# A change to a kernel

A Trainium2 kernel in raw Bass. Each change is traced through the code before it is run; then its result is given, and at the end why.

## The inputs

From the reference program:

~~~python
kernel_name = 'mk_audio_tower_d2_tok_audfeat1024_r4_d2a8c1'
~~~

The reference program's inputs, by name, type and shape:

~~~text
x: float32 [8, 750, 128]
L0_tok_W: float32 [256, 256]
L0_tok_b: float32 [256]
L0_tok_gamma: float32 [256]
L0_tok_beta: float32 [256]
L0_attn_Wq: float32 [256, 1024]
L0_attn_Wk: float32 [256, 1024]
L0_attn_Wv: float32 [256, 1024]
L0_attn_Wo: float32 [1024, 256]
L0_attn_bo: float32 [256]
L0_ffn_router_w: float32 [256, 4]
L0_ffn_router_b: float32 [4]
L0_ffn_w1: float32 [4, 256, 1024]
L0_ffn_w3: float32 [4, 256, 1024]
L0_ffn_w2: float32 [4, 1024, 256]
L1_attn_phazor_real: float32 [256]
L1_attn_phazor_imag: float32 [256]
L1_attn_phazor_init_real: float32 [256]
L1_attn_phazor_init_imag: float32 [256]
L1_attn_last_conv_real: float32 [256]
L1_attn_last_conv_imag: float32 [256]
L1_ffn_w_gate: float32 [768, 256]
L1_ffn_w_up: float32 [768, 256]
L1_ffn_w_down: float32 [256, 768]
~~~

## The kernel

This version passes the check below. Parts that the changes do not touch are left out, as marked.

~~~python
from contextlib import ExitStack
import numpy as np
import concourse.bass as bass
from concourse import mybir
from concourse.alu_op_type import AluOpType as ALU
F32 = mybir.dt.float32
F32R = mybir.dt.float32r
BF16 = mybir.dt.bfloat16
ACT = mybir.ActivationFunctionType
AX_X = mybir.AxisListType.X
AX_XY = mybir.AxisListType.XY
P = 128
# ... lines 13 to 16 left out
TOKENS = BATCH * TOK
DIM = 256
HALVES = DIM // P
# ... lines 20 to 22 left out
EXPERTS, FFN = 4, 1024
# ... lines 24 to 137 left out
def tokenize(nc, psum, hid, patches_dram, w_dram, bias, loads, vec, decay, tables_dram, spent):
    ctx, sb, sem = scopes(nc, spent)
    with ctx:
        patch = sb("patch", [P, 2, TOKENS])
        w = sb("tok_w", [P, 2, DIM])
# ... lines 143 to 300 left out
def attention(nc, psum, norm, hid_dram, weights, a, ident, bo, x_slots, spent):
    ctx, sb, sem = scopes(nc, spent)
    with ctx:
# ... lines 304 to 357 left out
        with nc.Block() as block:
            @block.sync
            def _(sp):
# ... lines 361 to 364 left out
                for e in range(EXPERTS):
                    sp.dma_start(x_slots[e * CAPACITY:(e + 1) * CAPACITY, :], a["c_slots"]).then_inc(slots_cleared, 16)
# ... lines 367 to 691 left out
TILE_SLOTS = 384
BLOCKS = TILE_SLOTS // P
CAPACITY = -(-TOKENS // TILE_SLOTS) * TILE_SLOTS
EXPERT_TILES = (2 * TOKENS - EXPERTS) // TILE_SLOTS + EXPERTS
CHUNKS = FFN // P
CHUNK_COLS = 4 * P + DIM
ROW = DIM + EXPERTS + 4
GATES_AT, ID_AT = DIM, DIM + EXPERTS
ALL_TILES = BATCH * TILES
MOE_CONSTS = {"ties": EXPERTS * EXPERTS, "upto": EXPERTS * EXPERTS, "region": EXPERTS, "expert": EXPERTS,
              "fills": CAPACITY // TILE_SLOTS, "tile": EXPERT_TILES, "tile_row": EXPERT_TILES}
# ... lines 703 to 712 left out
def dispatch(nc, psum, hid, a, consts, ident, x_slots, h_rows, onehot, where, spent, made):
    ctx, sb, sem = scopes(nc, made)
    with ctx:
        h_tm = sb("h_tm", [P, ALL_TILES, DIM])
# ... lines 717 to 727 left out
        before = sb("before", [P, P], BF16)
# ... lines 729 to 740 left out
        slots = sb("slots", [P, 2, 2, T])
        slots_u = sb("slots_u", [P, 2, 2, T], mybir.dt.uint32)
        fill = sb("fill", [P, EXPERTS, CAPACITY // TILE_SLOTS])
# ... lines 744 to 761 left out
        with nc.Block() as block:
            @block.sync
            def _(sp):
# ... lines 765 to 769 left out
                sp.dma_start(h_rows[TOKENS:TOKENS + P, :], a["c_slots"][0:P, 0:DIM]).then_inc(stored, 16)
                for b in range(BATCH):
                    sp.wait_ge(h_kept, T * (b + 1))
                    many, few = token_rows(h_rows, b)
# ... lines 774 to 827 left out
            def _(act):
                def keep_h(t):
                    b, k, n, at = tile_of(t)
                    act.wait_ge(h_turned, t + 1)
                    act.activation(h_tm[0:n, t, :], psum[0:n, BANK_H + t % 2, 0:DIM], ACT.Copy).then_inc(h_kept, 1)
# ... lines 833 to 857 left out
            def _(dve):
# ... lines 859 to 868 left out
                def normalise(t):
# ... lines 870 to 872 left out
                    dve.tensor_scalar(rows[0:n, t, 0:DIM], h_tm[0:n, t, :], moments[0:n, t, 0:1], rstd[0:n, t:t + 1],
# ... lines 874 to 905 left out
                def place_rows(b):
# ... lines 907 to 910 left out
                    dve.tensor_reduce(slots[:, b % 2, 1, :], slot[:], AX_X, ALU.max)
                    link(dve.tensor_reduce(slot_sum[:], slot[:], AX_X, ALU.add))
                    link(dve.tensor_tensor(slots[:, b % 2, 0, :], slot_sum[:], slots[:, b % 2, 1, :], ALU.subtract))
                    if b >= 2:
                        dve.wait_ge(scattered[b % 2], 16 * 2 * T * (b // 2))
                    dve.tensor_copy(slots_u[:, b % 2, :, :], slots[:, b % 2, :, :]).then_inc(slots_made, 1)
                def tile_table():
                    link(dve.tensor_tensor(ends[:], base[:], const("region"), ALU.subtract))
                    fills = (P, EXPERTS, CAPACITY // TILE_SLOTS)
# ... lines 920 to 934 left out
                    link(dve.scalar_tensor_tensor(start_of[:], start_of[:], -float(TILE_SLOTS), const("tile_row"),
                                                  ALU.mult, ALU.add))
                    link(dve.tensor_scalar(place[:, 0, :], owner[:], float(EXPERTS - 1), None, ALU.min))
                    link(dve.scalar_tensor_tensor(place[:, 1, :], place[:, 0, :], float(CAPACITY), start_of[:],
                                                  ALU.mult, ALU.add))
                    link(dve.tensor_scalar(place[:, 1, :], place[:, 1, :], float(EXPERTS * CAPACITY - TILE_SLOTS), None,
# ... lines 941 to 948 left out
                dve.tensor_copy(rows[:, :, ID_AT:ID_AT + 1], ids[:].rearrange("p (t o) -> p t o", o=1))
# ... lines 950 to 978 left out
def expert_tiles(nc, psum, a, x_slots, h_rows, onehot, where, ident, early_loads, up_gate, down, spent, made):
    ctx, sb, sem = scopes(nc, made)
    with ctx:
        RAW, RING = 4, CHUNKS
        xin = sb("slot_rows", [P, 2, BLOCKS, ROW])
        xt = [sb(f"slots_{part}", [P, 2, 2, TILE_SLOTS], F32R) for part in ("high", "low")]
        raw = sb("expert_raw", [P, RAW, CHUNK_COLS])
        w = [sb(f"expert_w_{part}", [P, RING, CHUNK_COLS], F32R) for part in ("high", "low")]
        silu = sb("silu", [P, 2, TILE_SLOTS])
        act_f = sb("expert_act", [P, 2, TILE_SLOTS])
        act_hl = [sb(f"expert_act_{part}", [P, 2, TILE_SLOTS], F32R) for part in ("high", "low")]
        picked = sb("picked", [P, 2, BLOCKS, EXPERTS])
        gate = sb("gate", [P, 2, BLOCKS])
        ids = sb("slot_ids", [P, 2, BLOCKS])
        y = sb("slot_out", [P, 2, BLOCKS, DIM])
# ... lines 994 to 1005 left out
        def group_view(n):
# ... lines 1007 to 1009 left out
            off = at % DIM
            return wraw[:, at - off:at - off + GROUP * DIM].rearrange("p (k n) -> p k n", k=GROUP)[:, :, off:off + P]
# ... lines 1012 to 1020 left out
        (w_high, w_low, x_turned, x_high, x_low, up_made, silu_made, act_made, high_made, low_made, down_made, y_kept,
         picked_made, gate_made, ids_kept, added, loaded) = (
            sem(f"expert_{n}") for n in
            "w_high w_low x_turned x_high x_low up_made silu_made act_made high_made low_made down_made y_kept "
            "picked_made gate_made ids_kept added loaded".split())
        AHEAD, TURN_AT, TURNED_AT, KEEP_AT, GATE_AT, LOAD_AT, ADD_AT = 4, (2, 4), (3, 5), 1, 2, 6, (2, 4, 6)[:BLOCKS]
        with nc.Block() as block:
            @block.sync
            def _(sp):
                def load_weights(m):
                    name, n = (("L1_ffn_w_up", DIM), ("L1_ffn_w_gate", DIM), ("L1_ffn_w_down", QFFN))[m]
                    sp.dma_start(wraw[:, m * QCOLS:(m + 1) * QCOLS].rearrange("p (t n) -> p t n", n=n),
                                 a[name].rearrange("(t p) n -> p t n", p=P)).then_inc(wq_in[m], 16)
                def rows_of(i):
                    at = sp.value_load(where[0:1, 1, i:i + 1], min_val=0, max_val=EXPERTS * CAPACITY - TILE_SLOTS)
# ... lines 1036 to 1039 left out
                    sp.dma_start(xin[:, i % 2, :, :], x_slots[bass.ds(at, TILE_SLOTS), :]
# ... lines 1041 to 1058 left out
            def _(pe):
                def turn(i, c):
# ... lines 1061 to 1066 left out
                    for k in range(BLOCKS):
# ... lines 1068 to 1070 left out
                def up(g):
# ... lines 1072 to 1077 left out
                    for k in range(2):
                        for n, (hw, hx) in enumerate(three):
                            for c in range(2):
                                at = (2 * k + c) * P
                                last = pe.matmul(psum[:, 2 * k + g % 2, 0:TILE_SLOTS], w[hw][:, f, at:at + P],
                                                 xt[hx][:, i % 2, c, :], start=(n == c == 0), stop=(n == 2 and c == 1))
                    last.then_inc(up_made, 1)
                def down(g):
                    i, f = g // CHUNKS, g % CHUNKS
                    if f == 0 and i:
                        pe.wait_ge(y_kept, BLOCKS * i)
                    pe.wait_ge(low_made, g + 1)
                    for s in range(BLOCKS):
                        for n, (ha, hw) in enumerate(three):
                            last = pe.matmul(psum[:, BANK_DOWN + s, 0:DIM], act_hl[ha][:, g % 2, P * s:P * (s + 1)],
                                             w[hw][:, f, 4 * P:4 * P + DIM], start=(n == f == 0),
# ... lines 1094 to 1119 left out
            def turned(i, c):
                return psum[:, BANK_TURN, 0:TILE_SLOTS], [x[:, i % 2, c, :] for x in xt]
            @block.scalar
            def _(act):
# ... lines 1124 to 1129 left out
                def keep_out(i):
                    act.wait_ge(down_made, CHUNKS * (i + 1))
                    act.wait_ge(gate_made, i + 1)
                    if i >= 2:
                        act.wait_ge(added, 16 * BLOCKS * (i - 1))
                    act.activation(y[:, i % 2, 1, :], psum[:, BANK_DOWN + 1, 0:DIM], ACT.Copy,
# ... lines 1136 to 1142 left out
                for g in range(last_chunk):
# ... lines 1144 to 1147 left out
                    act.activation(silu[:, g % 2, :], psum[:, g % 2, 0:TILE_SLOTS], ACT.Silu).then_inc(silu_made, 1)
# ... lines 1149 to 1164 left out
            @block.vector
            def _(dve):
                def keep_low(i, c):
                    src, dst = turned(i, c)
                    dve.wait_ge(x_high, 2 * i + c + 1)
                    dve.tensor_tensor(dst[1], src, dst[0].bitcast(F32), ALU.subtract).then_inc(x_low, 1)
                def keep_out(i):
                    dve.wait_ge(down_made, CHUNKS * (i + 1))
                    dve.wait_ge(gate_made, i + 1)
                    if i >= 2:
                        dve.wait_ge(added, 16 * BLOCKS * (i - 1))
                    for s in range(0, BLOCKS, 2):
                        dve.tensor_scalar(y[:, i % 2, s, :], psum[:, BANK_DOWN + s, 0:DIM], gate[:, i % 2, s:s + 1], None,
                                          ALU.mult).then_inc(y_kept, 1)
                def gates(i):
                    dve.wait_ge(x_in[i % 2], 16 * (i // 2) + 16)
                    if i >= 2:
                        dve.wait_ge(y_kept, BLOCKS * (i - 1))
                        dve.wait_ge(added, 16 * BLOCKS * (i - 1))
                    dve.tensor_tensor(picked[:, i % 2, :, :], xin[:, i % 2, :, GATES_AT:GATES_AT + EXPERTS],
                                      onehot[:, i:i + 1, :].broadcast_to((P, BLOCKS, EXPERTS)),
                                      ALU.mult).then_inc(picked_made, 1)
                    dve.tensor_copy(ids[:, i % 2, :].rearrange("p (k o) -> p k o", o=1),
                                    xin[:, i % 2, :, ID_AT:ID_AT + 1]).then_inc(ids_kept, 1)
                    dve.wait_ge(picked_made, i + 1)
                    dve.tensor_reduce(gate[:, i % 2, :], picked[:, i % 2, :, :], AX_X, ALU.add).then_inc(gate_made, 1)
                done = [0]
                def link(ins):
                    done[0] += 1
                    ins.then_inc(wq_step, 1)
                    dve.wait_ge(wq_step, done[0])
                split = lambda n: group_view(n).rearrange("p k (b q) -> p k b q", q=QBLOCK)
                per_block = lambda x: x.rearrange("p k (b o) -> p k b o", o=1).broadcast_to((P, GROUP, P // QBLOCK, QBLOCK))
                def measure_weights(n):
                    u = n % 2
                    dve.wait_ge(wq_in[n // 4], 16)
                    link(dve.tensor_reduce(wscale[:, u, :, :], split(n), AX_X, ALU.max, apply_absolute_value=True))
                    link(dve.tensor_scalar(wscale[:, u, :, :], wscale[:, u, :, :], 1.0 / WEIGHT_MAX, TINY, ALU.mult, ALU.max))
                    link(dve.reciprocal(winv[:, u, :, :], wscale[:, u, :, :]))
                def round_weights(n):
                    u = n % 2
                    link(dve.tensor_tensor(split(n), split(n), per_block(winv[:, u, :, :]), ALU.mult))
                    link(dve.tensor_scalar(group_view(n), group_view(n), MAGIC, MAGIC, ALU.add, ALU.subtract))
                    dve.tensor_tensor(split(n), split(n), per_block(wscale[:, u, :, :]), ALU.mult).then_inc(wq_made, 1)
                keep_low(0, 0)
                keep_low(0, 1)
                for g in range(last_chunk):
                    i, f = g // CHUNKS, g % CHUNKS
                    dve.wait_ge(silu_made, g + 1)
                    if g >= 2:
                        dve.wait_ge(low_made, g - 1)
                    dve.tensor_tensor(act_f[:, g % 2, :], psum[:, 2 + g % 2, 0:TILE_SLOTS], silu[:, g % 2, :],
                                      ALU.mult).then_inc(act_made, 1)
                    if i and f == KEEP_AT:
                        keep_out(i - 1)
                    dve.wait_ge(high_made, g + 1)
                    dve.tensor_tensor(act_hl[1][:, g % 2, :], act_f[:, g % 2, :], act_hl[0][:, g % 2, :].bitcast(F32),
                                      ALU.subtract).then_inc(low_made, 1)
                    if f == GATE_AT:
                        gates(i)
                    if i + 1 < N and f in TURNED_AT:
                        keep_low(i + 1, TURNED_AT.index(f))
                    if f == MEASURE_AT and group_of(i, 0) is not None:
                        measure_weights(group_of(i, 0))
                    if f == ROUND_AT and group_of(i, 0) is not None:
                        round_weights(group_of(i, 0))
                    if f == WKEEP_AT and group_of(i, 1) is not None:
                        n = group_of(i, 1)
                        dve.wait_ge(wq_high, n + 1)
                        dve.tensor_tensor(group_dst(n, 1), psum[:, BANK_TURN, 0:GROUP * P].rearrange("p (k n) -> p k n", k=GROUP),
                                          group_dst(n, 0).bitcast(F32), ALU.subtract).then_inc(wq_low, 1)
                keep_out(N - 1)
            @block.gpsimd
            def _(pool):
                for s in spent:
                    pool.sem_clear(s)
                def split_low(g):
                    pool.wait_ge(w_high, g + 1)
                    pool.tensor_tensor(w[1][:, g % RING, :], raw[:, g % RAW, :], w[0][:, g % RING, :].bitcast(F32),
                                       ALU.subtract).then_inc(w_low, 1)
# ... lines 1245 to 1252 stand in the diff
                for g in range(AHEAD):
                    split_low(g)
                for g in range(last_chunk):
                    i, f = g // CHUNKS, g % CHUNKS
                    if g + AHEAD < last_chunk:
                        split_low(g + AHEAD)
                    if i and f in ADD_AT:
                        add(i - 1, ADD_AT.index(f))
                for s in range(BLOCKS):
                    add(N - 1, s)
                pool.wait_ge(added, 16 * BLOCKS * N)
def recurrence(nc, psum, norm, peaks, h_rows, late_rows, consts, ident, vec, decay, turn, feed, spent, made):
    ctx, sb, sem = scopes(nc, made)
    with ctx:
        T = TILES
        h = sb("late_h", [P, BATCH, T, DIM])
        x = sb("late_x", [P, 2, T, DIM])
        stats = sb("late_stats", [P, 2, T, 6])
        moments = sb("late_moments", [P, 2, T, 2])
        std = sb("late_std", [P, 2, T])
        rstd = sb("late_rstd", [P, 2, T])
        shift = sb("late_shift", [P, 2, T])
        xt = sb("late_xt", [P, 2, HALVES, TOK])
        fed = sb("fed", [P, 2, 2, HALVES, TOK])
        state = sb("state", [P, 2, 2, HALVES, TOK])
        minus = sb("minus_ident", [P, P])
        joined = sb("joined", [P, 2, T, DIM])
        y = sb("last_x", [P, 2, T, DIM])
        stats2 = sb("last_stats", [P, 2, T, 6])
        moments2 = sb("last_moments", [P, 2, T, 2])
        std2 = sb("last_std", [P, 2, T])
        rstd2 = sb("last_rstd", [P, 2, T])
        shift2 = sb("last_shift", [P, 2, T])
        lasts = (vec["L1_attn_last_conv_real"], vec["L1_attn_last_conv_imag"])
        h_in = [sem(f"rec_h_in{b}") for b in range(BATCH)]
        stored = [sem(f"rec_stored{u}") for u in range(2)]
        (summed, std_made, rstd_made, x_made, x_turned, xt_kept, fed_re, fed_im, scanned, turned_back, join_made, join_kept,
         summed2, std2_made, rstd2_made, y_made, y_turned, norm_kept, peak_made, step, prepared) = (
            sem(f"rec_{n}") for n in
            "summed std_made rstd_made x_made x_turned xt_kept fed_re fed_im scanned turned_back join_made join_kept "
            "summed2 std2_made rstd2_made y_made y_turned norm_kept peak_made step prepared".split())
        BANK_X, BANK_J, BANK_N = 0, 2, 6
        here = lambda b: 0 <= b < BATCH
        def join_bank(b, k):
            return psum[0:TILE_ROWS[k], BANK_J + 2 * (b % 2) + k // 2, DIM * (k % 2):DIM * (k % 2) + DIM]
        with nc.Block() as block:
            @block.sync
            def _(sp):
                for b in range(BATCH):
                    many, few = token_rows(h_rows, b)
                    sp.dma_start(h[:, b, 0:2, :], many).then_inc(h_in[b], 16)
                    sp.dma_start(h[0:TILE_ROWS[2], b, 2, :], few).then_inc(h_in[b], 16)
                for b in range(BATCH):
                    sp.wait_ge(join_kept, T * (b + 1))
                    many, few = token_rows(late_rows, b)
                    sp.dma_start(many, joined[:, b % 2, 0:2, :]).then_inc(stored[b % 2], 16)
                    sp.dma_start(few, joined[0:TILE_ROWS[2], b % 2, 2, :]).then_inc(stored[b % 2], 16)
                for u in range(2):
                    sp.wait_ge(stored[u], 16 * BATCH)
            @block.tensor
            def _(pe):
                def turn_x(b):
                    u = b % 2
                    pe.wait_ge(x_made, b + 1)
                    if b:
                        pe.wait_ge(xt_kept, b)
                    for c in range(HALVES):
                        for k in range(T):
                            n = TILE_ROWS[k]
                            last = pe.transpose(psum[:, BANK_X + c, P * k:P * k + n],
                                                x[0:n, u, k, P * c:P * (c + 1)], ident[0:n, 0:n])
                    last.then_inc(x_turned, 1)
                def join(b):
                    u = b % 2
                    if b >= 2:
                        pe.wait_ge(join_kept, T * (b - 1))
                    pe.wait_ge(turned_back, 2 * b + 2)
                    for k in range(T):
                        n, at = TILE_ROWS[k], join_bank(b, k)
                        for c in range(HALVES):
# ... lines 1333 to 1523 left out
QCOLS = QFFN * DIM // P
# ... lines 1525 to 1527 left out
def weight_groups(up_gate, down):
    groups = []
    for m in range(2):
        for c in range(HALVES):
            for g in range(0, QCHUNKS, GROUP):
                groups.append((m * QCOLS + g * DIM + c * P, DIM,
# ... lines 1534 to 1539 left out
def quantised_ffn(nc, psum, norm, up, peaks_x, a, consts, ident, up_gate, down, late_rows, out):
    ctx, sb, sem = scopes(nc)
    up_dram = nc.dram_tensor("up_spill", [P, QCHUNKS, TOKENS], F32, kind="Internal").ap()
    three = ((0, 0), (0, 1), (1, 0))
    with ctx:
# ... lines 1545 to 1547 left out
        areas = [sb(f"q_tokens_{part}", [P, HALVES * TOKENS], F32R) for part in ("high", "low")]
# ... lines 1549 to 1554 left out
        gate = sb("q_gate", [P, QCHUNKS, TOKENS])
# ... lines 1556 to 1559 left out
        late = sb("q_late", [P, 2, TILES, DIM])
# ... lines 1561 to 1566 left out
        order = [(BATCH - UPS + k) % BATCH for k in range(BATCH)]
# ... lines 1568 to 1581 left out
        with nc.Block() as block:
# ... lines 1583 to 1611 left out
            def _(pe):
# ... lines 1613 to 1629 left out
                def product(n):
# ... lines 1631 to 1634 left out
                    for t in range(TILES):
                        rows = TILE_ROWS[t]
                        for k, (hw, hx) in enumerate(three):
                            for c in range(QCHUNKS):
                                last = pe.matmul(psum[0:rows, TILES * u + t, 0:DIM],
# ... lines 1640 to 1722 left out
            def _(dve):
# ... lines 1724 to 1788 left out
                    dve.tensor_scalar(shared[:, n % 2, :, :], gate[:, :, tokens_of(n)], I_OUT, MAGIC,
                                      ALU.mult, ALU.add).then_inc(p_made, 1)
                def low_product(n):
                    dve.wait_ge(p_high, n + 1)
                    dve.scalar_tensor_tensor(prod_low[:, n % 2, :, :], shared[:, n % 2, :, :], MAGIC,
                                             prod_high[:, n % 2, :, :].bitcast(F32), ALU.subtract,
                                             ALU.subtract).then_inc(p_low, 1)
                def result(n):
                    u = n % 2
                    dve.wait_ge(late_in[u], 32 * (n // 2) + 32)
                    for t in range(TILES):
                        rows = TILE_ROWS[t]
                        dve.wait_ge(down_made, TILES * n + t + 1)
                        dve.scalar_tensor_tensor(late[0:rows, u, t, :], psum[0:rows, TILES * u + t, 0:DIM], S_OUT[0:rows, :],
                                                 late[0:rows, u, t, :], ALU.mult, ALU.add).then_inc(result_made, 1)
                dve.memset(one_row[:], 1.0).then_inc(prepared, 1)
                measure(STEP_X, peaks_x, S_X, I_X)
                rounded(0)
                for n in range(BATCH):
                    lower(n)
                    if n + 1 < BATCH:
                        rounded(n + 1)
                    if n:
                        gate_peak(n - 1)
                gate_peak(BATCH - 1)
                measure(STEP_GATE, peaks[:, GATE_, 0:BATCH], S_GATE, I_GATE, (peaked, BATCH))
                ready_gate(0)
                ready_gate(1)
                for m in range(UNITS + 1):
                    if m + 2 < UNITS:
                        ready_gate(m + 2)
                    if m:
                        ready_sig(m - 1)
                        up_peak(m - 1)
                    if m >= 3:
                        act_peak(m - 3)
                measure(STEP_UP, peaks[:, UP_, :], S_UP, I_UP, (peaked, BATCH + UNITS))
                act_peak(UNITS - 2)
                act_peak(UNITS - 1)
                measure(STEP_ACT, peaks[:, ACT_, :], S_ACT, I_ACT, (ranged, UNITS))
                link(dve.tensor_scalar(S_BOTH, S_ACT, S_UP, 1.0 / SIG_STEPS, ALU.mult, ALU.mult))
                for k in range(BATCH):
                    multiply(k)
                    out_peak(k)
                measure(STEP_OUT, peaks[:, OUT_, 0:BATCH], S_OUT, I_OUT, (ranged, UNITS + BATCH), S_BOTH)
                round_product(0)
                round_product(1)
                low_product(0)
                for n in range(BATCH):
                    if n + 2 < BATCH:
                        round_product(n + 2)
                    if n + 1 < BATCH:
                        low_product(n + 1)
                    result(n)
            @block.gpsimd
            def _(pool):
                def scale_sig(m):
                    s = sig[:, m % RING, :, :]
                    pool.wait_ge(sig_made, m + 1)
                    pool.tensor_scalar(s, s, SIG_STEPS, MAGIC, ALU.mult, ALU.add).then_inc(sig_scaled, 1)
                def weigh(m):
                    c, t = half(m)
                    pool.wait_ge(sig_ready, m + 1)
                    pool.tensor_tensor(gate[:, c, t], gate[:, c, t], sig[:, m % RING, :, :], ALU.mult).then_inc(prod_made, 1)
                for m in range(UNITS + 1):
                    if m < UNITS:
                        scale_sig(m)
                    if m:
                        weigh(m - 1)
def audio_tower(nc, a, out):
    with ExitStack() as ctx:
        psum = ctx.enter_context(nc.psum_tensor("psum", [P, 8, BANK], F32))
        hid_dram = nc.dram_tensor("hid_spill", [P, HALVES, TOKENS], F32, kind="Internal").ap()
        held = ctx.enter_context(nc.sbuf_tensor("held", [P, UPS * QCHUNKS * TOK], F32))
        norm = held[:, 0:HALVES * TOKENS].rearrange("p (c n) -> p c n", c=HALVES)
        ups = held[:].rearrange("p (s c n) -> p s c n", s=UPS, n=TOK)
        consts = ctx.enter_context(nc.sbuf_tensor("consts", [P, 4], F32))
        ones = ctx.enter_context(nc.sbuf_tensor("ones", [P, P], F32))
        decay = ctx.enter_context(nc.sbuf_tensor("decay", [P, HALVES], F32))
        tables_dram = nc.dram_tensor("tables_spill", [P, 2, 2, HALVES, TOK], F32, kind="Internal").ap()
# ... lines 1869 to 1875 stand in the diff
                   ("mean_made", "centered", "squared", "var_made", "std_made", "rstd_made", "normed")]
        const_in = ctx.enter_context(nc.semaphore("const_in"))
        with nc.Block() as block:
            @block.sync
            def _(sp):
                sp.dma_start(consts[:], a["c_columns"]).then_inc(const_in, 16)
                sp.dma_start(ident[:], a["c_ident"]).then_inc(const_in, 16)
                sp.dma_start(vectors[:], a["vectors"]).then_inc(const_in, 16)
                sp.wait_ge(const_in, 48)
            @block.vector
            def _(dve):
                dve.memset(ones[:], 1.0 / DIM)
        spent = []
        with ExitStack() as attn:
            matrices = ("L0_attn_Wq", "L0_attn_Wk", "L0_attn_Wv", "L0_attn_Wo")
            cols = DIM * INNER // P
            weights = [[attn.enter_context(nc.sbuf_tensor(f"{n}_{part}", [P, cols], F32R))[:]
                        for part in ("high", "low")] for n in matrices]
            with ExitStack() as early:
                arrived = [early.enter_context(nc.semaphore(f"{n}_arrived")) for n in matrices]
                spilled = early.enter_context(nc.semaphore("hid_spilled"))
                split_sems = [early.enter_context(nc.semaphore(f"attn_w_{part}_made")) for part in ("high", "low")]
                spent += [*arrived, spilled, *split_sems]
                staged = [early.enter_context(nc.sbuf_tensor(f"{n}_staged", [P, cols], F32))[:] for n in matrices]
                with nc.sbuf_tensor("hid", [P, HALVES, TOKENS], F32) as hid:
                    loads = [(stage.rearrange("p (c n) -> p c n", n=a[n].shape[1]),
                              a[n].rearrange("(c p) n -> p c n", p=P), sem)
                             for stage, n, sem in zip(staged, matrices, arrived)]
                    tokenize(nc, psum, hid, a["patches"], a["L0_tok_W"], vec["L0_tok_b"], loads,
                             vec, decay, tables_dram, spent)
                    layernorm(nc, psum, ln_sems, "ln_tok", hid, hid, consts, ones, EPS_TOK,
                              (vec["L0_tok_gamma"], vec["L0_tok_beta"]))
                    layernorm(nc, psum, ln_sems, "ln_attn", hid, norm, consts, ones, EPS_LN,
                              load=(hid_dram, hid[:], spilled), ends=True,
                              behind=lambda block: split_weights(
                                  block, [(staged[i], *weights[i]) for i in range(4)], arrived, *split_sems))
            attention(nc, psum, norm, hid_dram, weights, a, ident, vec["L0_attn_bo"], x_slots, spent)
        up_gate = [ctx.enter_context(nc.sbuf_tensor(f"up_gate_{part}", [P, HALVES, 2 * QFFN], F32R))
                   for part in ("high", "low")]
        down = [ctx.enter_context(nc.sbuf_tensor(f"down_{part}", [P, QCHUNKS, DIM], F32R))
                for part in ("high", "low")]
        peaks_x = ctx.enter_context(nc.sbuf_tensor("peaks_x", [P, 2 * BATCH], F32))
        with ExitStack() as moe:
            onehot = moe.enter_context(nc.sbuf_tensor("tile_expert", [P, EXPERT_TILES, EXPERTS], F32))
            where = moe.enter_context(nc.sbuf_tensor("tile_where", [P, 2, EXPERT_TILES], mybir.dt.int32))
            turn, feed = (moe.enter_context(nc.sbuf_tensor(f"recur_{n}", [P, 2, HALVES, TOK], F32)) for n in ("turn", "feed"))
            route_sems, expert_sems, late_sems = [], [], []
            dispatch(nc, psum, norm, a, consts, ident, x_slots, h_rows, onehot, where, spent, route_sems)
            expert_tiles(nc, psum, a, x_slots, h_rows, onehot, where, ident,
                         [(turn[:], tables_dram[:, 0, :, :, :]), (feed[:], tables_dram[:, 1, :, :, :])],
                         up_gate, down, route_sems, expert_sems)
            recurrence(nc, psum, norm, peaks_x[:], h_rows, late_rows, consts, ident, vec, decay, turn, feed, expert_sems, late_sems)
        quantised_ffn(nc, psum, norm, ups, peaks_x[:], a, consts, ident, up_gate, down, late_rows, out)
def constants():
    columns = np.zeros((P, 4), np.float32)
    columns[:, EPS_TOK] = 1e-6
    columns[:, EPS_LN] = 1e-5
    columns[:, PLUS_MAGIC] = MAGIC
    columns[:, MINUS_MAGIC] = -MAGIC
    inv_freq = np.float32(1.0) / np.float32(10000.0) ** (np.arange(0, HEAD, 2, dtype=np.float32) / np.float32(HEAD))
    angle = np.arange(TOK, dtype=np.float32)[:, None] * inv_freq[None, :]
    pair = (np.arange(P) % HEAD) // 2
    sign = np.where(np.arange(P) % 2 == 0, -1.0, 1.0).astype(np.float32)[:, None]
    scale = np.float32(HEAD ** -0.25)
    cos = (np.cos(angle).T[pair] * scale).astype(np.float32)
    sin = (np.sin(angle).T[pair] * sign * scale).astype(np.float32)
    behind = np.arange(P)[None, :] > np.arange(P)[:, None]
    e = np.arange(EXPERTS)
    moe = {"ties": e[None, :] < e[:, None], "upto": e[None, :] <= e[:, None], "region": e * CAPACITY, "expert": e,
           "fills": np.arange(CAPACITY // TILE_SLOTS) * TILE_SLOTS, "tile": np.arange(EXPERT_TILES),
           "tile_row": np.arange(EXPERT_TILES) * TILE_SLOTS}
    moe = np.tile(np.concatenate([moe[n].reshape(-1) for n in MOE_CONSTS]).astype(np.float32), (P, 1))
# ... lines 1948 to 1954 stand in the diff
            "c_columns": columns, "c_ident": np.eye(P, dtype=np.float32)}
def lay_out(inputs):
    x = np.asarray(inputs["x"])
    padded = np.zeros((BATCH, TOK // (FREQ // PATCH) * PATCH, FREQ), np.float32)
    padded[:, :TIME] = x
    p = padded.reshape(BATCH, -1, PATCH, FREQ // PATCH, PATCH).transpose(2, 4, 0, 1, 3)
    a = {"patches": np.ascontiguousarray(p.reshape(2, P, TOKENS).transpose(1, 0, 2))}
    v = np.stack([np.asarray(inputs[name]) for name in VECTORS])
    a["vectors"] = np.ascontiguousarray(v.reshape(len(VECTORS), HALVES, P).transpose(2, 0, 1))
    w13 = [np.asarray(inputs[n]).reshape(EXPERTS, 2, P, CHUNKS, P).transpose(0, 3, 2, 1, 4).reshape(EXPERTS, CHUNKS, P, 2 * P)
           for n in ("L0_ffn_w1", "L0_ffn_w3")]
    w2 = np.asarray(inputs["L0_ffn_w2"]).reshape(EXPERTS, CHUNKS, P, DIM)
    a["experts"] = np.ascontiguousarray(np.concatenate([*w13, w2], axis=3))
    a["router_b"] = np.tile(np.asarray(inputs["L0_ffn_router_b"]), (P, 1))
    moved = ("x", "L0_ffn_w1", "L0_ffn_w3", "L0_ffn_w2", "L0_ffn_router_b")
    for name, v in inputs.items():
        if name not in moved and name not in VECTORS:
            a[name] = np.ascontiguousarray(np.asarray(v))
    return a
def kernel(**inputs):
    import concourse.bacc as bacc
    from concourse.bass_utils import run_bass_kernel_spmd
    nc = bacc.Bacc("TRN2", target_bir_lowering=False, num_devices=1)
    arrays = {f"in_{name}": v for name, v in {**lay_out(inputs), **constants()}.items()}
    args = {name: nc.dram_tensor(name, v.shape, mybir.dt.from_np(v.dtype), kind="ExternalInput").ap()
            for name, v in arrays.items()}
    out = nc.dram_tensor("out_features", (TOKENS, DIM), F32, kind="ExternalOutput").ap()
    audio_tower(nc, {name[3:]: v for name, v in args.items()}, out)
    got = run_bass_kernel_spmd(nc, [arrays], core_ids=[0]).results[0]["out_features"]
    return np.ascontiguousarray(got.reshape(BATCH, TOK, DIM))
~~~

## The check

Each version is built for the chip and then run in the instruction-level simulator with its race detector on. The run must end, and the outputs must be finite and agree with the reference within bounds. A version can fail by a data race, a semaphore race, a deadlock, NaN or inf, wrong values, a read of memory that it has not written, or a refusal by the build. The simulator fills memory that was never written with NaN and refuses most reads of bytes that still belong to an earlier tile.

## Change 1, to the kernel above

~~~diff
--- before.py
+++ after.py
@@ -1245,8 +1245,8 @@
                 def add(i, s):
                     pool.wait_ge(y_kept, BLOCKS * (i + 1))
                     pool.wait_ge(ids_kept, i + 1)
-                    if BLOCKS * i + s:
-                        pool.wait_ge(added, 16 * (BLOCKS * i + s))
+                    if s == 0 and i:
+                        pool.wait_ge(added, 16 * BLOCKS * i)
                     pool.indirect_dma_start(
                         h_rows, bass.IndirectOffsetOnAxis(ap=ids[:, i % 2, s:s + 1].bitcast(mybir.dt.uint32), axis=0),
                         y[:, i % 2, s, :], None, compute_op=ALU.add).then_inc(added, 16)
@@ -1869,7 +1869,7 @@
         ident = ctx.enter_context(nc.sbuf_tensor("ident", [P, P], F32))
         x_slots = nc.dram_tensor("x_slots", [EXPERTS * CAPACITY, ROW], F32, kind="Internal").ap()
         late_rows = nc.dram_tensor("late_rows", [TOKENS, DIM], F32, kind="Internal").ap()
-        h_rows = nc.dram_tensor("h_rows", [TOKENS + P, DIM], F32, kind="Internal").ap()
+        h_rows = nc.dram_tensor("h_rows", [TOKENS + TILE_SLOTS, DIM], F32, kind="Internal").ap()
         vectors = ctx.enter_context(nc.sbuf_tensor("vectors", [P, len(VECTORS), HALVES], F32))
         vec = {name: vectors[:, i, :] for i, name in enumerate(VECTORS)}
         ln_sems = [ctx.enter_context(nc.semaphore(f"ln_{n}")) for n in
@@ -1948,7 +1948,7 @@
     tile, lane = np.meshgrid(np.arange(ALL_TILES), np.arange(P))
     ids = (tile // TILES * TOK + tile % TILES * P + lane).astype(np.uint32).view(np.float32)
     slots = np.zeros((CAPACITY, ROW), np.float32)
-    slots[:, ID_AT] = (TOKENS + np.arange(CAPACITY) % P).astype(np.uint32).view(np.float32)
+    slots[:, ID_AT] = (TOKENS + np.arange(CAPACITY) % TILE_SLOTS).astype(np.uint32).view(np.float32)
     before = np.triu(np.ones((P, P), np.float32), 1)
     halves = lambda x: np.tile(x.reshape(2, HEAD, P).transpose(1, 0, 2), (2, 1, 1)).astype(np.float32)
     return {"c_moe": moe, "c_ids": ids, "c_slots": slots, "c_before": before, "c_ident_halves": halves(np.eye(P)), "c_cos": cos, "c_sin": sin, "c_mask": halves(np.where(behind, NEG, 0.0)),
~~~

### Trace

1. The diff, in order.
 - `add(i, s)`: the wait on `added` moves from before every add but the first to before `s == 0` of tiles i >= 1. It touches semaphore `added`, DRAM `h_rows`, and SBUF `ids` and `y`.
 - `h_rows`: its shape goes from `[TOKENS + P, DIM]` to `[TOKENS + TILE_SLOTS, DIM]`, so spare rows go from 128 to 384.
 - `slots[:, ID_AT]`: a filler slot's id goes from `TOKENS + j % 128` to `TOKENS + j % 384`.

2. Semaphore values, with BLOCKS = 384 / 128 = 3. Tile 0 issues adds 0, 1, 2 with no wait on `added`. Tile 1 at s = 0 waits for 48, and exactly 3 adds times 16 have been issued by then, so 48 means that all three landed. Tile 2 waits for 96. The last tile N-1 waits for 48(N-1), and the closing `pool.wait_ge(added, 16 * BLOCKS * N)` takes 48N. The Trainium skill page on DMA warns that two DMAs in flight on one semaphore can fill each other's count. Here every threshold is the full sum of what was issued, so an early increment of a later add cannot meet it.

3. Can the waits on `added` elsewhere be met early? `keep_out(i)` and `gates(i)` wait for `16 * BLOCKS * (i - 1)`. For i = 2 that is 48. Adds of tile 1 start only after 48 is reached, so 48 means tile 0 is complete. For i = 3, 96 means tiles 0 and 1. Each threshold falls on a tile boundary, where the pool still waits. The reuse of `y[:, i % 2]` and `ids[:, i % 2]` after two tiles stays covered.

4. Do the three adds in flight share a row of `h_rows`? The Trainium skill's DMA rules say an accumulate loses additions when another access of the same bytes lands in between. Blocks s = 0, 1, 2 of a tile belong to one expert region. In `place_rows` the max of `slot` and the sum minus that max give a token two places. Reading these as two distinct experts, a real token appears once per region; the lines that form `slot` are left out. Fillers in an aligned tile have j % 384 covering 0..383 once, so their ids differ across the blocks. Under the old modulo, slots 5, 133 and 261 all named TOKENS + 5; under the new one they name TOKENS + 5, + 133 and + 261. The real rows lie below TOKENS and cannot meet the fillers. The starts are `float(CAPACITY)` times an expert plus a multiple of TILE_SLOTS, capped at `EXPERTS * CAPACITY - TILE_SLOTS`; CAPACITY is a multiple of 384, so the tiles are aligned. This closes the overlap as far as the printed lines reach.

5. Bounds: the largest filler id is TOKENS + 383, and `h_rows` has TOKENS + 384 rows. It is in range. In float32 bit views the id is only moved: `xin` to `ids` is a float32 copy of a small integer's bits, as before. `a["c_slots"]` keeps its shape `[CAPACITY, ROW]`.

6. Who writes the new rows before the adds read them? An add with `compute_op=ALU.add` reads its destination first. The initial write of the spare rows is in `dispatch`: `sp.dma_start(h_rows[TOKENS:TOKENS + P, :], a["c_slots"][0:P, 0:DIM])`. It still covers P = 128 rows, TOKENS..TOKENS+127, and the diff does not touch it. The token stores `many, few = token_rows(h_rows, b)` cover each batch's token rows. No printed line writes TOKENS+128..TOKENS+383.

7. Are those rows really named? `x_slots` is filled per expert from `a["c_slots"]`, and only slots that receive a token are overwritten. A tile's tokens come first, so an expert whose count is not a multiple of 384 ends with fillers at its tile's highest positions. With 200 tokens in that tile, slots 200..383 carry ids TOKENS+200..TOKENS+383. Even a tile with 383 tokens names TOKENS+383. EXPERT_TILES is a fixed upper count, so wholly unused tiles may also bring such ids. Avoiding every filler above 127 would require all expert counts to be multiples of 384. Blocks s = 1 and s = 2 therefore accumulate onto unwritten DRAM in any ordinary routing.

8. Does the damage reach the output? A filler has zero data and gates from `slots = np.zeros(...)`, so the add is 0 + NaN and stays NaN in the spare row. `recurrence` loads only `token_rows(h_rows, b)`, so the final values need not show it. The read of never-written memory takes place all the same, at the first add of a filler with position 128 or more. Unused rows would be harmless only if nothing read them, and the accumulate does.

9. Weighing: the semaphore counts close, and the loosened order is supported by the wider id modulo. The certain fault is that the extended spare rows are never initialised while the accumulating DMA reads them, on every schedule. Forecast: the run stops on a read of unwritten `h_rows` bytes. A report of it as NaN on the way is the near alternative, and a race between the concurrent adds ranks below.

Verdict before the run: it reads memory that it has not written, or goes out of bounds (chance of passing: 8 in 100).

### Result

The version passed the check.

## Why change 1 passed

A near version failed with a data race:

~~~text
RaceCondition: Single-core race (core 0)
READ(h_rows) without proper synchronization with prior op WRITE(h_rows) that updates expert_added to 368, but this READ only waited on expert_added >= 336. Both are SDMA packets (numbered per (queue, engine) ring, over the whole run, in the order their producers registered them): prior is packet #70 on SWDGE queue 0 (qPoolDynamic) engine 8; current is packet #71 on SWDGE queue 0 (qPoolDynamic) engine 8: same ring (engine 8), but no packet from #70 up to (not including) #71 carries DMB, and a bit on the later packet itself orders nothing before it. Remedy: DMB on the earlier packet (or one betw [cut]
[cut]
~~~

From that version to this one:

~~~diff
--- before.py
+++ after.py
@@ -1870,5 +1870,5 @@
         x_slots = nc.dram_tensor("x_slots", [EXPERTS * CAPACITY, ROW], F32, kind="Internal").ap()
         late_rows = nc.dram_tensor("late_rows", [TOKENS, DIM], F32, kind="Internal").ap()
-        h_rows = nc.dram_tensor("h_rows", [TOKENS + P, DIM], F32, kind="Internal").ap()
+        h_rows = nc.dram_tensor("h_rows", [TOKENS + TILE_SLOTS, DIM], F32, kind="Internal").ap()
         vectors = ctx.enter_context(nc.sbuf_tensor("vectors", [P, len(VECTORS), HALVES], F32))
         vec = {name: vectors[:, i, :] for i, name in enumerate(VECTORS)}
@@ -1949,5 +1949,5 @@
     ids = (tile // TILES * TOK + tile % TILES * P + lane).astype(np.uint32).view(np.float32)
     slots = np.zeros((CAPACITY, ROW), np.float32)
-    slots[:, ID_AT] = (TOKENS + np.arange(CAPACITY) % P).astype(np.uint32).view(np.float32)
+    slots[:, ID_AT] = (TOKENS + np.arange(CAPACITY) % TILE_SLOTS).astype(np.uint32).view(np.float32)
     before = np.triu(np.ones((P, P), np.float32), 1)
     halves = lambda x: np.tile(x.reshape(2, HEAD, P).transpose(1, 0, 2), (2, 1, 1)).astype(np.float32)
~~~

The change lets the three adds of a tile be in flight together, so no row of `h_rows` may be named by two of them. The skill's DMA page says an accumulate reads its destination and writes it later, and a write landing in between is lost.

Fillers were the danger. `TOKENS + np.arange(CAPACITY) % TILE_SLOTS` gives an aligned 384-slot tile 384 different filler ids, and `h_rows` has `TOKENS + TILE_SLOTS` rows. Between tiles, `pool.wait_ge(added, 16 * BLOCKS * i)` takes the full sum issued.

The near version kept `% P`, so filler slots 128 apart shared a row. Its message fits: 336 = 48 · 7 is tile 7's wait, s = 0 raises the sum to 352, s = 1 to 368. The pair is likely the write of s = 1 and the read of s = 2, with nothing between them.

The printed initial store covers only `h_rows[TOKENS:TOKENS + P, :]`. The later spare rows likely accumulate onto unwritten DRAM, but `recurrence` loads only `token_rows(h_rows, b)`, so whatever they hold is discarded. The run did not refuse it.

On a chip. No chip run of this version is shown, and a pass in the simulator leaves that open.

The trace in hindsight. Steps 2 to 5 closed the real risks. The read that step 8 describes probably does take place. What went wrong is its claim "Unused rows would be harmless only if nothing read them, and the accumulate does", and step 9, which called the fault "certain" and forecast a stop. The stated check fills unwritten memory with NaN and lists a read of memory that the version has not written among the failures, but it does not say how such a read inside an accumulating DMA is treated. The trace took for granted that an accumulating DMA's read of unwritten DRAM would stop the run, and the run passed.

Step 8's own facts pointed the other way. The possible NaN stays in rows at or above TOKENS, the adds of one tile name other rows, and `recurrence` reads token rows alone through `many, few = token_rows(h_rows, b)`. No printed reader carries the spare rows to `out`. Step 6's finding that the printed store still covers P rows is correct, but it describes discarded data. That the checker flags such a read inside an accumulating DMA was an assumption drawn from the general list of failures, and the result shows no such report.

To carry over. When waits between accumulating DMAs are dropped, check that all adds now in flight together name distinct rows, dummy rows included. For an uninitialised float32 dummy row in DRAM that only accumulating DMAs touch, as here, follow its value to a consumer before forecasting a failure.
